# A change to a kernel

A Trainium2 kernel in raw Bass. Each change is traced through the code before it is run; then its result is given, and at the end why.

## The inputs

From the reference program:

~~~python
kernel_name = 'mk_adaln_attn_ffn_d1_seqx_r8_3b5f33'
~~~

The reference program's inputs, by name, type and shape:

~~~text
x: float32 [32, 128, 128]
cond_512: float32 [32, 64]
L0_cond_weight: float32 [128, 128]
L0_cond_bias: float32 [128]
L0_cond_affine_w: float32 [128, 64]
L0_cond_affine_b: float32 [128]
L0_attn_Wq: float32 [128, 1024]
L0_attn_Wk: float32 [128, 256]
L0_attn_Wv: float32 [128, 256]
L0_attn_Wpost: float32 [1024, 128]
L0_cond2_k_aff_w: float32 [128, 64]
L0_cond2_k_aff_b: float32 [128]
L0_cond2_k_w: float32 [128, 128]
L0_cond2_k_b: float32 [128]
L0_cond2_o_aff_w: float32 [128, 64]
L0_cond2_o_aff_b: float32 [128]
L0_cond2_o_w: float32 [128, 128]
L0_cond2_o_b: float32 [128]
L0_ffn_gate_w: float32 [8, 128]
L0_ffn_W1: float32 [8, 128, 128]
L0_ffn_b1: float32 [8, 128]
L0_ffn_W2: float32 [8, 128, 128]
L0_ffn_b2: float32 [8, 128]
~~~

## The kernel

This version passes the check below. Parts that the changes do not touch are left out, as marked.

~~~python
from contextlib import ExitStack
import numpy as np
import concourse.bass as bass
from concourse import mybir
F32 = mybir.dt.float32
BF16 = mybir.dt.bfloat16
I32 = mybir.dt.int32
ALU = mybir.AluOpType
ACT = mybir.ActivationFunctionType
AX = mybir.AxisListType
P = 128
BATCH = 32
TOKENS = BATCH * P
COND = 64
GROUPS, HPG, KEY = 4, 4, 64
HEADS = GROUPS * HPG
CHUNKS = HEADS * KEY // P
MH, MD = 16, 8
SHIFTS = MH // 2 + 1
EXPERTS = 8
CAP = int(1.25 * TOKENS / EXPERTS)
QUAD = 4
QUADS = BATCH // QUAD
CLAMP = 256.0
EPS = 1e-8
KEY_SCALE = 1.0 / KEY ** 0.5
MIX_SCALE = 1.0 / MD ** 0.5
EARLY, RECENT = range(BATCH - QUAD), range(BATCH - QUAD, BATCH)
LOOP_FROM, LOOP_TO = 4, BATCH - 2
def build(nc, xT, condT, aff_wT, aff_b, mod_wT, mod_b, wq, wk, wv, wpost, gate_wT,
          w1, b1T, w2, b2, out):
    ctx = ExitStack()
    with ctx:
        def sb(name, shape, dt=F32):
            return ctx.enter_context(nc.sbuf_tensor(name, shape, dt))
        def pb(name, shape, dt=F32):
            return ctx.enter_context(nc.psum_tensor(name, shape, dt))
        def sem(name):
            return ctx.enter_context(nc.semaphore(name))
# ... lines 40 to 50 left out
        modb_sb = sb("modb_sb", [P, 3])
        wq_sb = sb("wq_sb", [P, HEADS * KEY])
        wk_sb = sb("wk_sb", [P, GROUPS * KEY])
        wv_sb = sb("wv_sb", [P, GROUPS * KEY])
        wpost_sb = sb("wpost_sb", [P, CHUNKS, P])
        gate_sb = sb("gate_sb", [P, EXPERTS])
# ... lines 57 to 69 left out
        y_raw = sb("y_raw", [P, P])
        yT = sb("yT", [P, P])
        qT = sb("qT", [P, 2, HEADS, P])
        q16 = sb("q16", [P, 2, HEADS, P], BF16)
        k_one = sb("k_one", [P, 2, GROUPS, P])
        k16 = sb("k16", [P, 2, GROUPS, P], BF16)
        v1 = sb("v1", [P, 2, GROUPS, KEY + 1])
        row_max = sb("row_max", [P, P])
        neg_max = sb("neg_max", [P, P])
        prob = sb("prob", [P, 2, HPG, P])
        recip_den = sb("recip_den", [P, 2, HPG])
        att = sb("att", [P, HEADS, KEY])
        attT = sb("attT", [P, CHUNKS, P])
        x1s = sb("x1s", [P, P])
# ... lines 84 to 124 left out
        misc = [pb(f"misc{i}", [P, QUAD, P]) for i in range(3)]
# ... lines 126 to 128 left out
        def att_bank(g):
            return bank_a[g % 2][:, 0:HPG * (KEY + 1)].rearrange("p (w e) -> p w e", e=KEY + 1)
        s_ld_mod, s_ld_modw, s_ld_x0, s_ld_x, s_ld_qkv = (sem("ld_mod"), sem("ld_modw"), sem("ld_x0"),
                                                         sem("ld_x"), sem("ld_qkv"))
        s_ld_post, s_ld_ffn = sem("ld_post"), sem("ld_ffn")
        s_out = sem("out_written")
        s_const, s_blank, s_zero = sem("const"), sem("blank"), sem("zero")
        s_style_mm, s_style, s_sq, s_power_mm = sem("style_mm"), sem("style"), sem("sq"), sem("power_mm")
        s_power, s_root, s_demod = sem("power"), sem("root"), sem("demod")
        s_xs, s_y_mm, s_y_raw, s_yT, s_xy = sem("xs"), sem("y_mm"), sem("y_raw"), sem("yT"), sem("xy")
        s_q_mm, s_q, s_kv_mm, s_k, s_v = sem("q_mm"), sem("q"), sem("kv_mm"), sem("k"), sem("v")
        s_q16, s_k16 = sem("q16"), sem("k16")
        s_s_mm, s_max, s_t_mm, s_prob = sem("s_mm"), sem("max"), sem("t_mm"), sem("prob")
        s_av_mm, s_rden, s_att = sem("av_mm"), sem("rden"), sem("att")
# ... lines 143 to 158 left out
        ROUTE_STEPS = {}
        def n(b):
            return b + 1
        def need(eng, s, v):
            if not (isinstance(v, int) and v <= 0):
                eng.wait_ge(s, v)
        def has(b):
            return not isinstance(b, int) or 0 <= b < BATCH
        def bank_users(bank, s):
            a, c, h, d = s + 1, s - 1, s - 2, s - 3
            return ((("q0", a, [(s_q, 4 * a + 2)]), ("q1", a, [(s_q, 4 * a + 4)]),
                     ("kv", a, [(s_v, n(a)), (s_k, 2 * n(a))]), ("y", a + 1, [(s_y_raw, n(a + 1))])),
                    (("att0", c, [(s_attT, 2 * c + 1)]), ("neg", s, [(s_neg, n(s))]), ("kx", c, [(s_kxT, n(c))]),
                     ("kxn", c, [(s_kx2, n(c))]), ("o", d, [(s_tok, n(d))])),
                    (("att1", c, [(s_attT, 2 * c + 2)]), ("post", c, [(s_x1T, n(c))]), ("mix", d, [(s_mixT, n(d))])))[bank]
        def bank_free(eng, bank, s, use):
            now = bank_users(bank, s)
            at = [u[0] for u in now].index(use)
            for _, b, readers in (*reversed(now[:at]), *reversed(bank_users(bank, s - 1))):
                if has(b):
                    for sm, v in readers:
                        eng.wait_ge(sm, v)
                    return
        def slots(eng, slot):
            for s in range(-2, LOOP_FROM):
                slot(s, s % 2)
            with eng.Fori(LOOP_FROM // 2, LOOP_TO // 2) as two:
                slot(two * 2, 0)
                slot(two * 2 + 1, 1)
            for s in range(LOOP_TO, BATCH + 3):
                slot(s, s % 2)
        def s_is(s, number):
            return isinstance(s, int) and s == number
        def late(s):
            return isinstance(s, int) and s > BATCH
        def col(b):
            return bass.ds(b * P, P)
        block = ctx.enter_context(nc.Block())
        @block.vector
        def _(dve):
            V = nc.vector
            V.memset(ones[:, :], 1.0).then_inc(s_zero, 1)
            V.memset(b2_rows[:, :, :], 0.0).then_inc(s_zero, 1)
            V.memset(k_one[KEY:P, :, :, :], 0.0).then_inc(s_zero, 1)
            V.memset(k16[KEY:P, :, :, :], 0.0).then_inc(s_zero, 1)
            V.memset(qT[KEY:P, :, :, :], 0.0).then_inc(s_zero, 1)
            V.memset(q16[KEY:P, :, :, :], 0.0).then_inc(s_zero, 1)
            dve.wait_ge(s_zero, 3)
            V.memset(k_one[KEY:KEY + HEADS, :, :, :], 1.0).then_inc(s_zero, 1)
            V.memset(v1[:, :, :, :], 1.0).then_inc(s_zero, 1)
            V.memset(row_max[:, :], 0.0).then_inc(s_zero, 1)
            dve.wait_ge(s_ld_modw, 16)
            V.tensor_tensor(modw_sq[:, :, :], modw_sb[:, :, :], modw_sb[:, :, :], ALU.mult).then_inc(s_sq, 1)
            dve.wait_ge(s_style, 3)
            V.tensor_tensor(style_sq[:, :, :], style[:, :, :], style[:, :, :], ALU.mult).then_inc(s_sq, 1)
            dve.wait_ge(s_power_mm, 1)
            V.tensor_scalar(power[:, :, :], misc[1][:, 0, 0:3 * BATCH].rearrange("p (m b) -> p m b", m=3),
                            EPS, None, ALU.add).then_inc(s_power, 1)
            dve.wait_ge(s_root, 1)
            V.reciprocal(inv_root[:, :, :], root[:, :, :]).then_inc(s_demod, 1)
            dve.wait_ge(s_demod, 1)
            V.tensor_tensor(newton[:, :, :], inv_root[:, :, :], inv_root[:, :, :], ALU.mult).then_inc(s_demod, 1)
            dve.wait_ge(s_demod, 2)
            V.tensor_tensor(newton[:, :, :], newton[:, :, :], power[:, :, :], ALU.mult).then_inc(s_demod, 1)
            dve.wait_ge(s_demod, 3)
            V.tensor_scalar(newton[:, :, :], newton[:, :, :], -0.5, 1.5, ALU.mult, ALU.add).then_inc(s_demod, 1)
            dve.wait_ge(s_demod, 4)
            V.tensor_tensor(demod[:, :, :], newton[:, :, :], inv_root[:, :, :], ALU.mult).then_inc(s_demod, 1)
            dve.wait_ge(s_zero, 9)
            def group_max(s, g):
                dve.wait_ge(s_s_mm, 4 * s + g + 1)
                need(dve, s_neg_mm, n(s - 1))
                V.tensor_reduce(row_max[:, KEY + HPG * g:KEY + HPG * (g + 1)], bank_s[:, :, :], AX.X,
                                ALU.max).then_inc(s_max, 1)
            def invert(s, g):
                dve.wait_ge(s_av_mm, 4 * s + g + 1)
                need(dve, s_att, 4 * s + g - 1)
                V.reciprocal(recip_den[:, g % 2, :].unsqueeze(2), att_bank(g)[:, :, KEY:KEY + 1]).then_inc(s_rden, 1)
            def normalise(s, g):
                need(dve, s_attT_mm, 2 * n(s - 1))
                dve.wait_ge(s_rden, 4 * s + g + 1)
                V.tensor_tensor(att[:, HPG * g:HPG * (g + 1), :], att_bank(g)[:, :, 0:KEY],
                                recip_den[:, g % 2, :].unsqueeze(2).to_broadcast([P, HPG, KEY]),
                                ALU.mult).then_inc(s_att, 1)
            steps = [0]
            def step(ins):
                steps[0] += 1
                ins.then_inc(s_rt, 1)
                dve.wait_ge(s_rt, steps[0])
                return steps[0]
            def over_e(t):
                return t.unsqueeze(2).to_broadcast([P, t.shape[1], EXPERTS])
            def over_t(t, tiles=range(BATCH)):
                return t[:, :].unsqueeze(1).to_broadcast([P, len(tiles), EXPERTS])
            def part(t, tiles):
                return t[:, tiles[0]:tiles[-1] + 1]
            def first_choice(tiles):
                lg, rs, cd, fi = (part(t, tiles) for t in (logits, rest, cand, first))
                top, key_ = part(r_max, tiles), part(r_key, tiles)
                step(V.tensor_reduce(top, lg, AX.X, ALU.max))
                ROUTE_STEPS["exp", tiles[0]] = step(V.tensor_tensor(rs, lg, over_e(top), ALU.subtract))
                step(V.scalar_tensor_tensor(out=cd, in0=rs, scalar=0.0, in1=over_t(rank8, tiles),
                                            op0=ALU.is_equal, op1=ALU.mult))
                step(V.tensor_reduce(key_, cd, AX.X, ALU.max))
                step(V.tensor_tensor(fi, over_t(rank8, tiles), over_e(key_), ALU.is_equal))
            def second_choice(tiles, exps):
                rs, cd, fi, ch, gt = (part(t, tiles) for t in (rest, cand, first, chosen, gates))
                top, key_ = part(r_max, tiles), part(r_key, tiles)
                dve.wait_ge(s_rt_exp, exps)
                step(V.scalar_tensor_tensor(out=rs, in0=fi, scalar=-2.0, in1=gt, op0=ALU.mult, op1=ALU.add))
                step(V.tensor_reduce(top, rs, AX.X, ALU.max))
                step(V.tensor_tensor(cd, rs, over_e(top), ALU.is_equal))
                step(V.tensor_tensor(cd, cd, over_t(rank8, tiles), ALU.mult))
                step(V.tensor_reduce(key_, cd, AX.X, ALU.max))
                step(V.tensor_tensor(ch, over_t(rank8, tiles), over_e(key_), ALU.is_equal))
                step(V.tensor_tensor(ch, ch, fi, ALU.add))
            def slot(s, j):
                a, c, h, d = s + 1, s - 1, s - 2, s - 3
                A, B, C, H, D = has(a), has(s), has(c), has(h), has(d)
                ja, jc, jh, jd = 1 - j, 1 - j, j, 1 - j
                if A:
                    dve.wait_ge(s_yT, n(a))
                    V.tensor_tensor(x_all[:, col(a)], x_all[:, col(a)], yT[:, :], ALU.add).then_inc(s_xy, 1)
                if B:
                    group_max(s, 3)
                if D:
                    dve.wait_ge(s_weight, n(d))
                    need(dve, s_mix, n(d - 1))
                    V.tensor_tensor(mix_lo[:, :, :].rearrange("p r (h e) -> p r h e", e=MD),
                                    weight[:, jd, 0:MH // 2, :].unsqueeze(3).to_broadcast([P, MH // 2, MH, MD]),
                                    bass.AP(kx2, jd * 2 * P, [[4 * P, P], [MD, MH // 2], [MD, MH], [1, MD]]),
                                    ALU.mult).then_inc(s_lo, 1)
                if D:
                    V.tensor_reduce(h_den[:, :], weight[:, jd, :, :].rearrange("p r h -> p h r"), AX.X,
                                    ALU.add).then_inc(s_hden, 1)
                    dve.wait_ge(s_lo, 4 * d + 1)
                    V.tensor_tensor(mix_lo[:, 0:4, :], mix_lo[:, 0:4, :], mix_lo[:, 4:8, :], ALU.add).then_inc(s_lo, 1)
                if C:
                    dve.wait_ge(s_post_mm, n(c))
                    dve.wait_ge(s_xy, n(c))
                    V.tensor_tensor(x_all[:, col(c)], misc[2][:, 0, :], x_all[:, col(c)], ALU.add).then_inc(s_x1T, 1)
                if D:
                    dve.wait_ge(s_hden, n(d))
                    V.reciprocal(h_rden[:, :], h_den[:, :]).then_inc(s_hrden, 1)
                    dve.wait_ge(s_lo, 4 * d + 2)
# ... lines 304 to 306 left out
                def mixed():
                    if D:
                        dve.wait_ge(s_lo, 4 * d + 4)
                        dve.wait_ge(s_hi, 4 * d + 4)
                        V.tensor_tensor(mix_sum[:, :], mix_lo[:, 0, :], mix_hi[:, 0, :], ALU.add).then_inc(s_msum, 1)
                        dve.wait_ge(s_hrden, n(d))
                        dve.wait_ge(s_msum, n(d))
                        need(dve, s_mixT_mm, n(d - 1))
                        V.tensor_tensor(mix[:, :].rearrange("p (h e) -> p h e", e=MD),
                                        mix_sum[:, :].rearrange("p (h e) -> p h e", e=MD),
                                        h_rden[:, :].unsqueeze(2).to_broadcast([P, MH, MD]), ALU.mult).then_inc(s_mix, 1)
                def head_scores():
# ... lines 319 to 336 left out
                    if H:
                        dve.wait_ge(s_hmax, n(h))
                        need(dve, s_weight, n(h - 1))
                        V.tensor_tensor(shifted[:, :, :], score[:, :, 0:MH],
                                        h_max[:, :].unsqueeze(1).to_broadcast([P, MH, MH]),
                                        ALU.subtract).then_inc(s_shifted, 1)
                if s_is(s, BATCH + 2):
                    dve.wait_ge(s_log, 1)
                    dve.wait_ge(s_const, 3)
                    first_choice(EARLY)
                if late(s):
                    head_scores()
                    mixed()
                    if s == BATCH + 2:
                        second_choice(EARLY, 1)
                else:
                    mixed()
                    head_scores()
                if A:
                    dve.wait_ge(s_k, 2 * n(a))
                    need(dve, s_s_mm, 4 * n(a - 2))
                    V.tensor_copy(k16[0:KEY, ja, :, :], k_one[0:KEY, ja, :, :]).then_inc(s_k16, 1)
                if B:
                    invert(s, 0)
# ... lines 361 to 364 left out
                if A:
                    group_max(a, 0)
                if B:
                    normalise(s, 1)
                if A:
                    group_max(a, 1)
                if B:
                    invert(s, 2)
                if B:
                    normalise(s, 2)
                if A:
                    group_max(a, 2)
                if B:
                    invert(s, 3)
                if B:
                    normalise(s, 3)
                if has(a + 1):
                    dve.wait_ge(s_y_raw, n(a + 1))
                    need(dve, s_kv_mm, n(a))
                    need(dve, s_xy, n(a))
                    V.tensor_scalar(yT[:, :], y_raw[:, :], CLAMP, -CLAMP, ALU.min, ALU.max).then_inc(s_yT, 1)
            slots(dve, slot)
            dve.wait_ge(s_log, 2)
# ... lines 388 to 433 left out
        def _(sp):
            for t, src in ((cond_sb[:, :], condT), (affw_sb[:, :, :], aff_wT), (affb_sb[:, :], aff_b),
                           (modb_sb[:, :], mod_b)):
                sp.dma_start(t, src).then_inc(s_ld_mod, 16)
            sp.dma_start(modw_sb[:, :, :], mod_wT).then_inc(s_ld_modw, 16)
            half = TOKENS // 2
            sp.dma_start(x_all[:, 0:QUAD * P], xT[:, 0:QUAD * P]).then_inc(s_ld_x0, 16)
            sp.dma_start(wk_sb[:, :], wk).then_inc(s_ld_qkv, 16)
            sp.dma_start(wv_sb[:, :], wv).then_inc(s_ld_qkv, 16)
            sp.dma_start(wq_sb[:, :], wq).then_inc(s_ld_qkv, 16)
            sp.dma_start(x_all[:, QUAD * P:half], xT[:, QUAD * P:half]).then_inc(s_ld_x, 16)
            sp.dma_start(x_all[:, half:TOKENS], xT[:, half:TOKENS]).then_inc(s_ld_x, 16)
            sp.dma_start(wpost_sb[:, :, :], wpost.rearrange("(c k) n -> k c n", k=P)).then_inc(s_ld_post, 16)
            sp.dma_start(gate_sb[:, :], gate_wT).then_inc(s_ld_post, 16)
            sp.dma_start(w1_sb[:, :, :], w1.rearrange("e h f -> h e f")).then_inc(s_ld_ffn, 16)
            sp.dma_start(w2_sb[:, :, :], w2.rearrange("e h f -> h e f")).then_inc(s_ld_ffn, 16)
            sp.dma_start(b1_sb[:, :], b1T).then_inc(s_ld_ffn, 16)
            sp.wait_ge(s_zero, 2)
            for i in range(P // EXPERTS):
                sp.dma_start(b2_rows[i * EXPERTS:(i + 1) * EXPERTS, i, :], b2).then_inc(s_ld_ffn, 16)
            sp.wait_ge(s_rt, ROUTE_STEPS["n"])
            before_last = sp.value_load(n_run[0:1, 1:2], min_val=1, max_val=EXPERTS - 1)
            for q in range(QUADS):
                sp.wait_ge(s_e, before_last * (QUADS * QUAD) + (q + 3) * QUAD)
                sp.dma_start(out[q * QUAD * P:(q + 1) * QUAD * P, :].rearrange("(t p) c -> p t c", p=P),
                             acc_all[:, q * QUAD:(q + 1) * QUAD, :]).then_inc(s_out, 16)
            sp.wait_ge(s_out, 16 * QUADS)
        @block.tensor
        def _(pe):
            mm = nc.tensor.matmul
            pe.wait_ge(s_ld_mod, 64)
            for m in range(3):
                last = mm(misc[0][:, 0, m * BATCH:(m + 1) * BATCH], affw_sb[:, m, :], cond_sb[:, :],
                          start=(m == 0), stop=True, skip_group_check=True)
            last.then_inc(s_style_mm, 1)
            pe.wait_ge(s_sq, 2)
            for m in range(3):
                last = mm(misc[1][:, 0, m * BATCH:(m + 1) * BATCH], modw_sq[:, m, :], style_sq[:, m, :],
                          start=(m == 0), stop=True, skip_group_check=True)
            last.then_inc(s_power_mm, 1)
            pe.wait_ge(s_power, 1)
            pe.wait_ge(s_const, 1)
            pe.wait_ge(s_ld_qkv, 48)
            def scores(s, j, g):
                need(pe, s_max, 4 * s + g)
                pe.wait_ge(s_q16, 2 * s + g // 2 + 1)
                for w in range(HPG):
                    last = mm(bank_s[:, w, :], q16[:, j, HPG * g + w, :], k16[:, j, g, :],
                              start=(w == 0), stop=True, skip_group_check=True)
                last.then_inc(s_s_mm, 1)
            def scores_t(s, j, g):
                need(pe, s_prob, 4 * s + g - 1)
                pe.wait_ge(s_own, 4 * s + g + 1)
                mm(bank_t[g % 2][:, :, :], k_one[:, j, g, :], qT[:, j, HPG * g:HPG * (g + 1), :],
                   start=True, stop=True).then_inc(s_t_mm, 1)
            def attend(s, j, g):
                pe.wait_ge(s_prob, 4 * s + g + 1)
                need(pe, s_att, 4 * s + g - 1)
                for w in range(HPG):
                    last = mm(att_bank(g)[:, w, :], prob[:, g % 2, w, :], v1[:, j, g, :],
                              start=(w == 0), stop=True, skip_group_check=True)
                last.then_inc(s_av_mm, 1)
            def queries(b, half):
                for c in range(4 * half, 4 * half + 4):
                    last = mm(misc[0][:, c % 4, :], wq_sb[:, c * P:(c + 1) * P], yT[:, :],
                              start=(c % 4 == 0), stop=True, skip_group_check=True)
                last.then_inc(s_q_mm, 1)
            def att_transpose(b, half):
                pe.wait_ge(s_att, 4 * b + 2 * half + 2)
                for c in range(4 * half, 4 * half + 4):
                    last = nc.tensor.transpose(misc[1 + half][:, c % 4, :],
                                               att[:, 2 * c:2 * c + 2, :].rearrange("p h e -> p (h e)"),
                                               ident[:, :])
                last.then_inc(s_attT_mm, 1)
            half_early = len(EARLY) // 2
            def gate_logits(tiles):
                bank = bank_s if tiles[0] in EARLY else misc[0]
                pe.wait_ge(s_tok, tiles[-1] + 1)
                for b in tiles:
                    last = mm(bank[:, :, :].rearrange("p w f -> p (w f)")[:, b * EXPERTS:(b + 1) * EXPERTS],
                              tok_all[:, col(b)], gate_sb[:, :], start=(b in (EARLY[0], RECENT[0])), stop=True, skip_group_check=True)
                last.then_inc(s_log_mm, 1)
            def x1_transpose(quads):
                pe.wait_ge(s_x1T, BATCH)
                for q in quads:
                    need(pe, s_x1n, q - 3)
                    for t in range(QUAD):
                        last = nc.tensor.transpose(bank_x[q % 4][:, t, :], x_all[:, col(q * QUAD + t)], ident[:, :])
                    last.then_inc(s_x1n_mm, 1)
            def slot(s, j):
                a, c, h, d = s + 1, s - 1, s - 2, s - 3
                A, B, C, H, D = has(a), has(s), has(c), has(h), has(d)
                ja = 1 - j
                if s_is(s, BATCH + 1):
                    gate_logits(EARLY[half_early:])
                if s_is(s, BATCH + 2):
                    gate_logits(RECENT[:-1])
                if C:
                    bank_free(pe, 1, s, "att0")
                    att_transpose(c, 0)
                if B:
                    scores(s, j, 3)
                if C:
                    bank_free(pe, 2, s, "att1")
                    att_transpose(c, 1)
                if A:
                    pe.wait_ge(s_yT, n(a))
                    queries(a, 0)
                if B:
                    bank_free(pe, 1, s, "neg")
                    pe.wait_ge(s_max, 4 * s + 4)
                    nc.tensor.transpose(misc[1][:, 0, :], row_max[:, :], ident[:, :]).then_inc(s_neg_mm, 1)
                if C:
                    if isinstance(s, int) and c == 0:
                        pe.wait_ge(s_ld_post, 32)
                    pe.wait_ge(s_attT, 2 * n(c))
                    for k in range(CHUNKS):
                        last = mm(misc[2][:, 0, :], wpost_sb[:, k, :], attT[:, k, :],
                                  start=(k == 0), stop=(k == CHUNKS - 1))
                    last.then_inc(s_post_mm, 1)
                if B:
                    scores_t(s, j, 0)
                if A:
                    bank_free(pe, 0, s, "q1")
                    queries(a, 1)
                if C:
                    bank_free(pe, 1, s, "kx")
                    pe.wait_ge(s_x1s, n(c))
                    mm(misc[1][:, 0, :], modw_sb[:, 1, :], x1s[:, :], start=True, stop=True).then_inc(s_kx_mm, 1)
                if B:
                    scores_t(s, j, 1)
                if C:
                    pe.wait_ge(s_kxT, n(c))
                    nc.tensor.transpose(misc[1][:, 0, :], kxT[:, :], ident[:, :]).then_inc(s_kxn_mm, 1)
                if D:
                    bank_free(pe, 2, s, "mix")
                    pe.wait_ge(s_mix, n(d))
                    nc.tensor.transpose(misc[2][:, 0, :], mix[:, :], ident[:, :]).then_inc(s_mixT_mm, 1)
                if B:
                    attend(s, j, 0)
                if A:
                    bank_free(pe, 0, s, "kv")
                    for i in range(2):
                        mm(misc[0][:, i, :], wk_sb[:, i * P:(i + 1) * P], yT[:, :],
                           start=(i == 0), stop=True, skip_group_check=True)
                    mm(misc[0][:, 2:4, :].rearrange("p a f -> p (a f)"), yT[:, :], wv_sb[:, :], start=False,
                       stop=True, skip_group_check=True).then_inc(s_kv_mm, 1)
                if D:
                    bank_free(pe, 1, s, "o")
                    pe.wait_ge(s_mixT, n(d))
                    mm(misc[1][:, 0, :], modw_sb[:, 2, :], mixT[:, :], start=True, stop=True).then_inc(s_o_mm, 1)
                if B:
                    scores_t(s, j, 2)
                if B:
                    attend(s, j, 1)
                if A:
                    pe.wait_ge(s_k16, n(a))
                    scores(a, ja, 0)
                if B:
                    scores_t(s, j, 3)
                if A:
                    scores(a, ja, 1)
                if B:
                    attend(s, j, 2)
                if A:
                    scores(a, ja, 2)
                if B:
                    attend(s, j, 3)
                if has(a + 1):
                    bank_free(pe, 0, s, "y")
                    pe.wait_ge(s_xs, n(a + 1))
                    mm(misc[0][:, 0, :], modw_sb[:, 0, :], xs[:, j, :], start=True, stop=True).then_inc(s_y_mm, 1)
                if s_is(s, BATCH):
                    pe.wait_ge(s_max, 4 * BATCH)
                    gate_logits(EARLY[:half_early])
                if s_is(s, BATCH + 2):
                    gate_logits(RECENT[-1:])
                    x1_transpose(range(QUADS // 2))
            slots(pe, slot)
            pe.wait_ge(s_log, 2)
            pe.wait_ge(s_rt, ROUTE_STEPS["count"])
            mm(misc[0][:, 0, 0:EXPERTS], ones[:, :], count[:, :], start=True, stop=True).then_inc(s_cnt_mm, 1)
            x1_transpose(range(QUADS // 2, QUADS))
            pe.wait_ge(s_rt, ROUTE_STEPS["gates"])
            for i in range(2):
                src = gates[:, i * 16:(i + 1) * 16, :].rearrange("p t e -> p (t e)")
                last = nc.tensor.transpose(misc[1][:, i, :], src, ident[:, :])
            last.then_inc(s_gT_mm, 1)
            pe.wait_ge(s_gT, 1)
            pe.wait_ge(s_x1n, QUADS)
            pe.wait_ge(s_ld_ffn, 16 * (3 + P // EXPERTS))
            for q in range(QUADS):
                need(pe, s_b2, q - len(bank_b) + 1)
                i = q * QUAD
                mm(bank_b[q % len(bank_b)], gatesT[:, i // 16, :],
                   b2_rows[:, i % 16:i % 16 + QUAD, :],
                   start=True, stop=True).then_inc(s_b2_mm, 1)
            def hidden(q, i):
                mm(bank_t[i][:, :, :], w1_now[:, :], tok_all[:, bass.ds(q * QUAD * P, QUAD * P)],
                   start=True, stop=True).then_inc(s_h_mm, 1)
            def output(k, q, i):
                pe.wait_ge(s_w2_now, k + 1)
                pe.wait_ge(s_h, k * QUADS + q + 1)
                pe.wait_ge(s_e, (k * QUADS + q + 1) * QUAD)
                for t in range(QUAD):
                    last = mm(bank_e[i][:, t, :], hT[:, i, t * P:(t + 1) * P],
                              w2_run[:, bass.ds(k, 1), :].rearrange("p a f -> p (a f)"),
                              start=(t == 0), stop=True, skip_group_check=True)
                last.then_inc(s_e_mm, 1)
            pe.wait_ge(s_tok, BATCH)
            pe.wait_ge(s_rt, ROUTE_STEPS["n"])
# ... lines 645 to 651 left out
                        output(k, two * 2 + i, i)
                        hidden(two * 2 + (2 + i), i)
                for i in range(2):
                    output(k, QUADS - 2 + i, i)
                pe.wait_ge(s_w1, k + 2)
                for i in range(2):
                    hidden(i, i)
        @block.scalar
        def _(act):
            def f(out_, in_, func=ACT.Copy, **kw):
                return nc.scalar.activation(out_, in_, func, **kw)
            act.wait_ge(s_ld_mod, 64)
            act.wait_ge(s_style_mm, 1)
            gains = (1.0 / COND ** 0.5, 1.0, 1.0)
            for m in range(3):
                f(style[:, m, :], misc[0][:, 0, m * BATCH:(m + 1) * BATCH], ACT.Identity,
                  bias=affb_sb[:, m:m + 1], scale=gains[m]).then_inc(s_style, 1)
            act.wait_ge(s_power, 1)
            f(root[:, :, :], power[:, :, :], ACT.Sqrt).then_inc(s_root, 1)
            act.wait_ge(s_demod, 5)
            act.wait_ge(s_zero, 9)
            def exp_scores(s, g):
                act.wait_ge(s_t_mm, 4 * s + g + 1)
                need(act, s_av_mm, 4 * s + g - 1)
                f(prob[:, g % 2, :, :], bank_t[g % 2][:, :, :], ACT.Exp, scale=KEY_SCALE).then_inc(s_prob, 1)
            def copy_q(b, j, half):
                act.wait_ge(s_q_mm, 2 * b + half + 1)
                need(act, s_t_mm, 4 * n(b - 2))
                need(act, s_q16, n(b - 2))
                for par in range(2):
                    f(qT[0:KEY, j, HEADS // 2 * half + par:HEADS // 2 * (half + 1):2, :],
                      misc[0][par * KEY:(par + 1) * KEY, :, :]).then_inc(s_q, 1)
            def copy_att(b, half):
                need(act, s_post_mm, n(b - 1))
                act.wait_ge(s_attT_mm, 2 * b + half + 1)
                f(attT[:, 4 * half:4 * half + 4, :], misc[1 + half][:, :, :]).then_inc(s_attT, 1)
            def route_exp(tiles):
                act.wait_ge(s_rt, ROUTE_STEPS["exp", tiles[0]])
                f(gates[:, tiles[0]:tiles[-1] + 1, :], rest[:, tiles[0]:tiles[-1] + 1, :], ACT.Exp).then_inc(s_rt_exp, 1)
            def copy_logits(tiles, products):
                act.wait_ge(s_log_mm, products)
                bank = bank_s if tiles[0] in EARLY else misc[0]
                cols = slice(tiles[0] * EXPERTS, (tiles[-1] + 1) * EXPERTS)
                f(logits[:, tiles[0]:tiles[-1] + 1, :].rearrange("p t e -> p (t e)"),
                  bank[:, :, :].rearrange("p w f -> p (w f)")[:, cols]).then_inc(s_log, 1)
            def copy_x1(quads):
                for q in quads:
                    act.wait_ge(s_x1n_mm, q + 1)
                    f(acc_all[:, q * QUAD:(q + 1) * QUAD, :], bank_x[q % 4]).then_inc(s_x1n, 1)
            def narrow_q(b, j, half):
                act.wait_ge(s_q, 4 * b + 2 * half + 2)
                need(act, s_s_mm, 4 * n(b - 2))
                heads = slice(HEADS // 2 * half, HEADS // 2 * (half + 1))
                f(q16[0:KEY, j, heads, :], qT[0:KEY, j, heads, :]).then_inc(s_q16, 1)
            def slot(s, j):
                a, c, h, d = s + 1, s - 1, s - 2, s - 3
                A, B, C, H, D = has(a), has(s), has(c), has(h), has(d)
                ja, jc, jh, jd = 1 - j, 1 - j, j, 1 - j
                def head_weights():
                    if H:
                        act.wait_ge(s_shifted, n(h))
                        need(act, s_mix, n(h - 2))
                        need(act, s_hi, 4 * n(h - 2))
                        f(weight[:, jh, :, :], shifted[:, :, :], ACT.Exp, scale=MIX_SCALE).then_inc(s_weight, 1)
                if s_is(s, BATCH + 2):
                    copy_logits(EARLY, 2)
                    route_exp(EARLY)
# ... lines 719 to 723 left out
                if B:
                    act.wait_ge(s_neg_mm, n(s))
                    need(act, s_own, 4 * n(s - 1))
                    f(neg_max[KEY:KEY + HEADS, :], misc[1][KEY:KEY + HEADS, 0, :], scale=-1.0).then_inc(s_neg, 1)
                if A:
                    copy_q(a, ja, 0)
# ... lines 730 to 744 left out
                    copy_q(a, ja, 1)
                if B:
                    exp_scores(s, 1)
                if C:
                    act.wait_ge(s_kxn_mm, n(c))
                    need(act, s_lo, 4 * n(c - 2))
                    need(act, s_hi, 4 * n(c - 2))
                    f(kx2[:, jc, :].rearrange("p (r f) -> p r f", r=2),
                      misc[1][:, 0:1, :].to_broadcast([P, 2, P])).then_inc(s_kx2, 1)
                if D:
                    act.wait_ge(s_mixT_mm, n(d))
                    need(act, s_o_mm, n(d - 1))
                    act.wait_ge(s_style, 3)
                    f(mixT[:, :], misc[2][:, 0, :], scale=style[:, 2, bass.ds(d, 1)]).then_inc(s_mixT, 1)
                if A:
                    act.wait_ge(s_kv_mm, n(a))
                    need(act, s_t_mm, 4 * n(a - 2))
                    need(act, s_k16, n(a - 2))
                    for src in range(2):
                        f(k_one[0:KEY, ja, src:GROUPS:2, :],
                          misc[0][src * KEY:(src + 1) * KEY, 0:2, :]).then_inc(s_k, 1)
                if A:
                    narrow_q(a, ja, 1)
                if not late(s):
                    head_weights()
                if A:
                    need(act, s_av_mm, 4 * n(a - 2))
                    f(v1[:, ja, :, 0:KEY],
                      misc[0][:, 2:4, :].rearrange("p a (g e) -> p (a g) e", e=KEY)).then_inc(s_v, 1)
                if B:
                    exp_scores(s, 2)
                if D:
                    act.wait_ge(s_o_mm, n(d))
                    act.wait_ge(s_demod, 5)
                    f(tok_all[:, col(d)], misc[1][:, 0, :], ACT.Identity, scale=demod[:, 2, bass.ds(d, 1)],
                      bias=modb_sb[:, 2:3]).then_inc(s_tok, 1)
                if B:
                    exp_scores(s, 3)
                if has(a + 1):
                    act.wait_ge(s_y_mm, n(a + 1))
                    need(act, s_yT, n(a))
                    act.wait_ge(s_demod, 5)
                    f(y_raw[:, :], misc[0][:, 0, :], ACT.Identity, scale=demod[:, 0, bass.ds(a + 1, 1)],
                      bias=modb_sb[:, 0:1]).then_inc(s_y_raw, 1)
                if s_is(s, BATCH + 2):
                    copy_logits(RECENT, 4)
            slots(act, slot)
            route_exp(RECENT)
            copy_x1(range(QUADS))
            act.wait_ge(s_gT_mm, 1)
            f(gatesT[:, :, :], misc[1][:, 0:2, :]).then_inc(s_gT, 1)
            def set_expert(k, e):
                f(gate_run[:, bass.ds(k, 1), :].rearrange("p a t -> p (a t)"),
                  gates[:, :, bass.ds(e, 1)].rearrange("p t a -> p (t a)")).then_inc(s_gate_now, 1)
                f(w2_run[:, bass.ds(k, 1), :], w2_sb[:, bass.ds(e, 1), :]).then_inc(s_w2_now, 1)
            def set_hidden(e):
                f(b1_now[:, :], b1_sb[:, bass.ds(e, 1)]).then_inc(s_b1, 1)
                f(w1_now[:, :], w1_sb[:, bass.ds(e, 1), :].rearrange("p a f -> p (a f)")).then_inc(s_w1, 1)
            def relu(count, i):
                act.wait_ge(s_h_mm, count)
                f(hT[:, i, :], bank_t[i][:, :, :].rearrange("p t f -> p (t f)"), ACT.Relu,
                  bias=b1_now[:, :]).then_inc(s_h, 1)
# ... lines 807 to 817 left out
                set_expert(k + 1, e)
                with act.Fori(0, QUADS // 2 - 1) as two:
                    for i in range(2):
                        relu(k * QUADS + two * 2 + (3 + i), i)
                act.wait_ge(s_h, k * QUADS + QUADS)
                act.wait_ge(s_demod, 5)
                set_hidden(e)
                act.wait_ge(s_b1, k + 2)
                for i in range(2):
                    relu(k * QUADS + (QUADS + 1 + i), i)
        @block.gpsimd
        def _(pool):
            G = nc.gpsimd
            G.memset(ident[:, :], 0.0).then_inc(s_blank, 1)
            G.memset(own_head[:, :], 0.0).then_inc(s_blank, 1)
            pool.wait_ge(s_blank, 2)
            G.affine_select(out=ident[:, :], in_=ident[:, :], compare_op=ALU.not_equal, fill=1.0, base=0,
                            pattern=[[-1, P]], channel_multiplier=1).then_inc(s_const, 1)
            G.affine_select(out=own_head[:, :], in_=own_head[:, :], compare_op=ALU.not_equal, fill=1.0, base=-KEY,
                            pattern=[[-1, HEADS]], channel_multiplier=1).then_inc(s_const, 1)
            pool.wait_ge(s_style, 3)
            def slot(s, j):
                a, c, h, d = s + 1, s - 1, s - 2, s - 3
                A, B, C, H, D = has(a), has(s), has(c), has(h), has(d)
                ja, jc, jh, jd = 1 - j, 1 - j, j, 1 - j
                def xs_of(b, jb):
                    need(pool, s_y_mm, n(b - 2))
                    pool.wait_ge(s_style, 3)
                    G.tensor_tensor(xs[:, jb, :], x_all[:, col(b)],
                                    style[:, 0, bass.ds(b, 1)].to_broadcast([P, P]), ALU.mult).then_inc(s_xs, 1)
                if D:
                    pool.wait_ge(s_weight, n(d))
                    need(pool, s_msum, n(d - 1))
                    G.tensor_tensor(mix_hi[:, :, :].rearrange("p r (h e) -> p r h e", e=MD),
                                    weight[:, jd, MH // 2:MH, :].unsqueeze(3).to_broadcast([P, MH // 2, MH, MD]),
                                    bass.AP(kx2, jd * 2 * P + MD * MH // 2,
                                            [[4 * P, P], [MD, MH // 2], [MD, MH], [1, MD]]),
                                    ALU.mult).then_inc(s_hi, 1)
                    for i, r in enumerate((4, 2, 1)):
                        pool.wait_ge(s_hi, 4 * d + i + 1)
                        G.tensor_tensor(mix_hi[:, 0:r, :], mix_hi[:, 0:r, :], mix_hi[:, r:2 * r, :],
                                        ALU.add).then_inc(s_hi, 1)
                if B:
                    pool.wait_ge(s_neg, n(s))
                    pool.wait_ge(s_const, 2)
                    rows = slice(KEY, KEY + HEADS)
                    if D:
                        pool.wait_ge(s_hi, 4 * n(d))
                    else:
                        pool.wait_ge(s_xs, n(s + 1))
                    for g in range(GROUPS):
                        need(pool, s_own, 4 * s + g)
                        need(pool, s_t_mm, 4 * n(s - 2))
                        heads = slice(HPG * g, HPG * (g + 1))
                        G.tensor_tensor(qT[rows, j, heads, :],
                                        neg_max[rows, :].unsqueeze(1).to_broadcast([HEADS, HPG, P]),
                                        own_head[rows, heads].unsqueeze(2).to_broadcast([HEADS, HPG, P]),
                                        ALU.mult).then_inc(s_own, 1)
                    pool.wait_ge(s_own, 4 * s + 4)
                if C:
                    pool.wait_ge(s_kx2, n(c))
                    need(pool, s_score, n(c - 1))
                    G.tensor_tensor(pair[:, :, :],
                                    bass.AP(kx2, jc * 2 * P, [[4 * P, P], [0, SHIFTS], [1, P]]),
                                    bass.AP(kx2, jc * 2 * P, [[4 * P, P], [MD, SHIFTS], [1, P]]),
                                    ALU.mult).then_inc(s_pair, 1)
                if isinstance(s, int) and s == -2:
                    pool.wait_ge(s_ld_x0, 16)
                if isinstance(s, int) and s + 2 == QUAD:
                    pool.wait_ge(s_ld_x, 32)
                if has(s + 2):
                    xs_of(s + 2, j)
                if isinstance(s, int) and s == 0:
                    for e in range(EXPERTS):
                        G.memset(index8[:, e:e + 1], float(e))
                        last = G.memset(rank8[:, e:e + 1], float(EXPERTS - e))
                    last.then_inc(s_const, 1)
                    pool.wait_ge(s_const, 3)
            slots(pool, slot)
_INS = ("xT", "condT", "aff_wT", "aff_b", "mod_wT", "mod_b", "wq", "wk", "wv", "wpost", "gate_wT",
        "w1", "b1T", "w2", "b2")
def kernel(x, cond_512, L0_cond_weight, L0_cond_bias, L0_cond_affine_w, L0_cond_affine_b, L0_attn_Wq,
# ... lines 900 to 915 left out
    arrays = {k: np.ascontiguousarray(v) for k, v in arrays.items()}
    nc = bacc.Bacc("TRN2", target_bir_lowering=False, num_devices=1)
    ins = [nc.dram_tensor(f"in_{k}", arrays[k].shape, mybir.dt.from_np(arrays[k].dtype),
                          kind="ExternalInput").ap() for k in _INS]
    out = nc.dram_tensor("out", (TOKENS, P), F32, kind="ExternalOutput").ap()
    build(nc, *ins, out)
    result = run_bass_kernel_spmd(nc, [{f"in_{k}": arrays[k] for k in _INS}], core_ids=[0])
    return result.results[0]["out"].reshape(BATCH, P, P)
~~~

## The check

Each version is built for the chip and then run in the instruction-level simulator with its race detector on. The run must end, and the outputs must be finite and agree with the reference within bounds. A version can fail by a data race, a semaphore race, a deadlock, NaN or inf, wrong values, a read of memory that it has not written, or a refusal by the build. The simulator fills memory that was never written with NaN and refuses most reads of bytes that still belong to an earlier tile.

## Change 1, to the kernel above

~~~diff
--- before.py
+++ after.py
@@ -193,6 +193,8 @@
             return isinstance(s, int) and s > BATCH
         def col(b):
             return bass.ds(b * P, P)
+        def qkv_bank(b, use):
+            return misc[("q0", "q1", "kv").index(use)] if s_is(b, 0) else misc[0]
         block = ctx.enter_context(nc.Block())
         @block.vector
         def _(dve):
@@ -201,8 +203,6 @@
             V.memset(b2_rows[:, :, :], 0.0).then_inc(s_zero, 1)
             V.memset(k_one[KEY:P, :, :, :], 0.0).then_inc(s_zero, 1)
             V.memset(k16[KEY:P, :, :, :], 0.0).then_inc(s_zero, 1)
-            V.memset(qT[KEY:P, :, :, :], 0.0).then_inc(s_zero, 1)
-            V.memset(q16[KEY:P, :, :, :], 0.0).then_inc(s_zero, 1)
             dve.wait_ge(s_zero, 3)
             V.memset(k_one[KEY:KEY + HEADS, :, :, :], 1.0).then_inc(s_zero, 1)
             V.memset(v1[:, :, :, :], 1.0).then_inc(s_zero, 1)
@@ -224,7 +224,7 @@
             V.tensor_scalar(newton[:, :, :], newton[:, :, :], -0.5, 1.5, ALU.mult, ALU.add).then_inc(s_demod, 1)
             dve.wait_ge(s_demod, 4)
             V.tensor_tensor(demod[:, :, :], newton[:, :, :], inv_root[:, :, :], ALU.mult).then_inc(s_demod, 1)
-            dve.wait_ge(s_zero, 9)
+            dve.wait_ge(s_zero, 7)
             def group_max(s, g):
                 dve.wait_ge(s_s_mm, 4 * s + g + 1)
                 need(dve, s_neg_mm, n(s - 1))
@@ -276,11 +276,11 @@
                 a, c, h, d = s + 1, s - 1, s - 2, s - 3
                 A, B, C, H, D = has(a), has(s), has(c), has(h), has(d)
                 ja, jc, jh, jd = 1 - j, 1 - j, j, 1 - j
+                if B:
+                    group_max(s, 3)
                 if A:
                     dve.wait_ge(s_yT, n(a))
                     V.tensor_tensor(x_all[:, col(a)], x_all[:, col(a)], yT[:, :], ALU.add).then_inc(s_xy, 1)
-                if B:
-                    group_max(s, 3)
                 if D:
                     dve.wait_ge(s_weight, n(d))
                     need(dve, s_mix, n(d - 1))
@@ -494,8 +494,9 @@
                               start=(w == 0), stop=True, skip_group_check=True)
                 last.then_inc(s_av_mm, 1)
             def queries(b, half):
+                bank = qkv_bank(b, ("q0", "q1")[half])
                 for c in range(4 * half, 4 * half + 4):
-                    last = mm(misc[0][:, c % 4, :], wq_sb[:, c * P:(c + 1) * P], yT[:, :],
+                    last = mm(bank[:, c % 4, :], wq_sb[:, c * P:(c + 1) * P], yT[:, :],
                               start=(c % 4 == 0), stop=True, skip_group_check=True)
                 last.then_inc(s_q_mm, 1)
             def att_transpose(b, half):
@@ -551,11 +552,12 @@
                         last = mm(misc[2][:, 0, :], wpost_sb[:, k, :], attT[:, k, :],
                                   start=(k == 0), stop=(k == CHUNKS - 1))
                     last.then_inc(s_post_mm, 1)
+                if A:
+                    if not s_is(a, 0):
+                        bank_free(pe, 0, s, "q1")
+                    queries(a, 1)
                 if B:
                     scores_t(s, j, 0)
-                if A:
-                    bank_free(pe, 0, s, "q1")
-                    queries(a, 1)
                 if C:
                     bank_free(pe, 1, s, "kx")
                     pe.wait_ge(s_x1s, n(c))
@@ -572,11 +574,13 @@
                 if B:
                     attend(s, j, 0)
                 if A:
-                    bank_free(pe, 0, s, "kv")
+                    if not s_is(a, 0):
+                        bank_free(pe, 0, s, "kv")
+                    bank = qkv_bank(a, "kv")
                     for i in range(2):
-                        mm(misc[0][:, i, :], wk_sb[:, i * P:(i + 1) * P], yT[:, :],
+                        mm(bank[:, i, :], wk_sb[:, i * P:(i + 1) * P], yT[:, :],
                            start=(i == 0), stop=True, skip_group_check=True)
-                    mm(misc[0][:, 2:4, :].rearrange("p a f -> p (a f)"), yT[:, :], wv_sb[:, :], start=False,
+                    mm(bank[:, 2:4, :].rearrange("p a f -> p (a f)"), yT[:, :], wv_sb[:, :], start=False,
                        stop=True, skip_group_check=True).then_inc(s_kv_mm, 1)
                 if D:
                     bank_free(pe, 1, s, "o")
@@ -669,7 +673,8 @@
             act.wait_ge(s_power, 1)
             f(root[:, :, :], power[:, :, :], ACT.Sqrt).then_inc(s_root, 1)
             act.wait_ge(s_demod, 5)
-            act.wait_ge(s_zero, 9)
+            act.wait_ge(s_zero, 7)
+            act.wait_ge(s_blank, 4)
             def exp_scores(s, g):
                 act.wait_ge(s_t_mm, 4 * s + g + 1)
                 need(act, s_av_mm, 4 * s + g - 1)
@@ -680,7 +685,7 @@
                 need(act, s_q16, n(b - 2))
                 for par in range(2):
                     f(qT[0:KEY, j, HEADS // 2 * half + par:HEADS // 2 * (half + 1):2, :],
-                      misc[0][par * KEY:(par + 1) * KEY, :, :]).then_inc(s_q, 1)
+                      qkv_bank(b, ("q0", "q1")[half])[par * KEY:(par + 1) * KEY, :, :]).then_inc(s_q, 1)
             def copy_att(b, half):
                 need(act, s_post_mm, n(b - 1))
                 act.wait_ge(s_attT_mm, 2 * b + half + 1)
@@ -762,7 +767,7 @@
                     need(act, s_k16, n(a - 2))
                     for src in range(2):
                         f(k_one[0:KEY, ja, src:GROUPS:2, :],
-                          misc[0][src * KEY:(src + 1) * KEY, 0:2, :]).then_inc(s_k, 1)
+                          qkv_bank(a, "kv")[src * KEY:(src + 1) * KEY, 0:2, :]).then_inc(s_k, 1)
                 if A:
                     narrow_q(a, ja, 1)
                 if not late(s):
@@ -770,7 +775,7 @@
                 if A:
                     need(act, s_av_mm, 4 * n(a - 2))
                     f(v1[:, ja, :, 0:KEY],
-                      misc[0][:, 2:4, :].rearrange("p a (g e) -> p (a g) e", e=KEY)).then_inc(s_v, 1)
+                      qkv_bank(a, "kv")[:, 2:4, :].rearrange("p a (g e) -> p (a g) e", e=KEY)).then_inc(s_v, 1)
                 if B:
                     exp_scores(s, 2)
                 if D:
@@ -835,6 +840,10 @@
                             pattern=[[-1, P]], channel_multiplier=1).then_inc(s_const, 1)
             G.affine_select(out=own_head[:, :], in_=own_head[:, :], compare_op=ALU.not_equal, fill=1.0, base=-KEY,
                             pattern=[[-1, HEADS]], channel_multiplier=1).then_inc(s_const, 1)
+            pool.wait_ge(s_const, 2)
+            G.memset(q16[KEY:P, :, :, :], 0.0).then_inc(s_blank, 1)
+            G.memset(qT[KEY:P, :, :, :], 0.0).then_inc(s_blank, 1)
+            pool.wait_ge(s_blank, 4)
             pool.wait_ge(s_style, 3)
             def slot(s, j):
                 a, c, h, d = s + 1, s - 1, s - 2, s - 3
~~~

### Trace

1. The diff, hunk by hunk.
- `qkv_bank(b, use)` is new: for the Python integer 0 it gives misc[0], misc[1] or misc[2] for q0, q1, kv; otherwise misc[0].
- DVE loses the zero memsets of `qT[KEY:P]` and `q16[KEY:P]`; the DVE and ACT waits on s_zero go from 9 to 7.
- DVE slot: `group_max(s, 3)` now precedes the add into `x_all[:, col(a)]`.
- PE: `queries` writes through `qkv_bank`; `queries(a, 1)` moves before `scores_t(s, j, 0)`; both bank_free calls are skipped when a is 0; the kv products use `qkv_bank(a, "kv")`.
- ACT: new `act.wait_ge(s_blank, 4)`; copies to qT, k_one and v1 read through `qkv_bank`.
- Pool: wait s_const 2, two memsets incrementing s_blank, wait s_blank 4.

2. Which trips take the new banks? `slots` starts with integers s=-2..3, so a=0 occurs only at s=-1. In the Fori, s is an expression and `s_is` gives False, so misc[0] is used. Writer and reader call the same function with the same b: `queries(a, 1)` with `copy_q(a, ja, 1)`, kv with the s_k and s_v copies. The names agree.

3. Counts. DVE now increments s_zero by ones, b2_rows, k_one, k16 (4), then k_one ones, v1, row_max (3): 7 in all. `dve.wait_ge(s_zero, 3)` still covers k_one, the third. SP's `wait_ge(s_zero, 2)` still covers b2_rows, the second. s_blank: 2 early, then 2 more, giving 4. Printed waits are 2 and 4, all increments coming from Pool, and the third is issued only after `pool.wait_ge(s_blank, 2)` has passed. Consistent.

4. Do readers of q16 rows 64..127 follow the Pool memset? PE `scores(0, 0, 0)` waits s_q16 >= 1; that comes from ACT `narrow_q`, issued after `act.wait_ge(s_blank, 4)`. Ordered. k16's memset is covered the same way by ACT's wait for s_zero 7. For qT, `scores_t` waits s_own, incremented by Pool after `pool.wait_ge(s_blank, 4)`. Pool's own writes to qT[64:80] also follow that wait. Rows 80..127 keep zeros. Operands are SBUF, bf16 and fp32, start partition 64, 64 partitions; no PSUM on Pool.

5. Startup cycle? ACT produces style (s_style 3) before waiting s_blank 4. Pool does the memsets before `pool.wait_ge(s_style, 3)` and they need only s_const 2, its own. No loop.

6. misc[1] at s=-1: previous user is the power product, read by DVE with `.then_inc(s_power, 1)`; PE did `pe.wait_ge(s_power, 1)`. So q1 of tile 0 may be written there without bank_free. misc[2] has no earlier printed user. misc[0]: y of tile 0 was written in slot -2, read by ACT to y_raw, clamped to yT; PE waits s_yT 1 before `queries(0, 0)`. Clean.

7. Who overwrites misc[1] next, and has ACT read q1? Slot -1 has no bank 1 user (c, s, d all negative). At s=0, `bank_free(pe, 1, 0, "neg")` looks at att0 with c=-1 and at slot -1's users: none exist, so it emits no wait and knows nothing of q1. The transpose then writes misc[1]. But in slot -1 PE runs `scores(0, ja, 2)`, waiting s_q16 >= 0+1+1 = 2. That increment is `narrow_q(0, ., 1)`, behind `act.wait_ge(s_q, 4)`, and s_q reaches 4 only after both halves' copies, the last two reading misc[1]. The read is ordered before the write by a wait on PE itself.

8. Same question for misc[2], tile 0's kv. Next user is att1 at s=1 with c=0; `bank_free(pe, 2, 1, "att1")` finds nobody in slot 0 (c=-1, d=-3) and waits nothing. PE in slot -1 passed `bank_free(pe, 0, -1, "y")`: reversed first entry is kv with b=0, giving waits s_v >= 1 and s_k >= 2. These are exactly the readers of misc[2]. Ordered.

9. Then does y of tile 1, written to misc[0] after that same call, follow the q0 copies of misc[0]? The call waits only kv's readers, now in another bank. The s_v copy is issued after `narrow_q(0, ., 1)`, whose `wait_ge(s_q, 4)` ACT passed. So s_v >= 1 implies s_q >= 4, q0's two copies included. Held by a wait and not merely by queue order.

10. Could banks collide in time during slot -1? PE writes misc[1] while ACT reads misc[0], and misc[2] while ACT reads misc[1]. Each is [128, 4, 128] fp32, 2048 bytes per partition, one bank each; the PSUM page puts the collision at bank and quadrant, so separate banks are safe. ACT reads q1 after s_q_mm 2, kv after s_kv_mm 1. Accumulation bits: `start` on c=4 and on i=0 clears the whole new bank over 128 partitions; wv with start=False then overwrites columns 256..511. Correct values.

11. Slot 0, a=1: q0 goes to misc[0]; PE waits s_yT 2, which follows s_y_raw 2. `bank_free(pe, 0, 0, "q1")` waits s_q 4*1+2 = 6, counting 4 from tile 0 and 2 from q0. kv waits s_q 8. Normal pattern resumes.

12. Does moving `queries(a, 1)` ahead of `scores_t(s, j, 0)` close a cycle? At s=10, PE waits s_q >= 46. ACT must run the neg copy (s_neg_mm 11, issued earlier on PE), then `copy_q(11, ., 0)`: s_q_mm 23 issued, s_t_mm 4*n(9)=40, from slot 9, s_q16 10. None needs scores_t of slot 10. exp_scores(10, 0) needs that product, itself behind s_own and s_neg, so it cannot sit in unseen lines 719 to 723 ahead of the neg copy; `copy_q` follows that directly. For s=31, A is false and nothing moves. s=30 is like the middle trip. Pool's s_own chain needs s_neg 11 and s_weight of slot 9: already on their way.

13. DVE reorder: `group_max(s, 3)` waits s_s_mm 4s+4. PE's `scores(s, j, 3)` comes before `pe.wait_ge(s_yT, n(a))` and needs s_max 4s+3 and s_q16 2s+2, both from the slot before; att_transpose(c, 0) before it needs s_att 4c+2, also earlier, and s_tok from slot s-1. No link to s_xy n(a). The add still precedes the yT rewrite, which keeps `need(dve, s_xy, n(a))`, and x1's add keeps s_xy n(c). yT's PE readers end with kv; the clamp waits s_kv_mm n(a), and q1 is still before kv on PE. The two swapped instructions touch different memory: row_max and bank_s, against x_all and yT.

14. head_scores, lines 361 to 364 and 730 to 744 are partly or wholly left out; exp_scores(s, 0) is treated above.

15. Weighing: the riskiest new access is the unguarded transpose at s=0 into misc[1] over tile 0's second query half, since bank_users does not know of it. It is closed by `pe.wait_ge(s_q16, 2 * s + g // 2 + 1)` together with narrow_q's wait on s_q; misc[2] is closed by the y call's s_v and s_k waits. The relocated memsets are closed by `act.wait_ge(s_blank, 4)`. No fault found on the printed lines; the forecast is a pass.

Verdict before the run: it passes the check (chance of passing: 90 in 100).

### Result

The version passed the check.

## Why change 1 passed

A near version failed with a data race:

~~~text
RaceCondition: Serialization hazard (Pool instruction with Q7 core 4 writing SBUF partitions 64-79 then Pool instruction with Q7 core 0 writing SBUF partitions 64-79): the earlier instruction is Pool instruction #9 and engine Pool is only synchronized with Pool instructions through #6 when the current instruction issues; two Q7 cores both reading, or both writing, the same 16 SBUF partitions at the same time can corrupt data and hang the Pool engine (seen on trn2 hardware). Make the Pool engine wait for the earlier instruction's completion before it issues the current one.
Earlier instruction:
[cut]
~~~

From that version to this one (the hunks that bear on the fault; 7 others are left out):

~~~diff
--- before.py
+++ after.py
@@ -835,4 +841,5 @@
             G.affine_select(out=own_head[:, :], in_=own_head[:, :], compare_op=ALU.not_equal, fill=1.0, base=-KEY,
                             pattern=[[-1, HEADS]], channel_multiplier=1).then_inc(s_const, 1)
+            pool.wait_ge(s_const, 2)
             G.memset(q16[KEY:P, :, :, :], 0.0).then_inc(s_blank, 1)
             G.memset(qT[KEY:P, :, :, :], 0.0).then_inc(s_blank, 1)
~~~

The risky place is the Pool prologue. Both `affine_select` calls start at partition 0 and reach past partition 79 (`own_head[rows, heads]` is read up to there; the declarations are left out), so core 4 writes partitions 64-79. `G.memset(q16[KEY:P, :, :, :], 0.0)` starts at partition 64; cores are counted from the operand's start, so core 0 writes 64-79. The buffers differ, but the message's rule concerns two Q7 cores both writing the same 16 partitions, not the same bytes.

The added `pool.wait_ge(s_const, 2)` makes Pool wait for both selects before the memset issues. The near version lacks that line, and its run reports this: core 4, then core 0, on partitions 64-79, with Pool not synchronized with the earlier instruction. The message is cut before naming the pair, but the added wait orders only the two selects, so the earlier instruction is an `affine_select`, and the first one after it that starts at partition 64 is the q16 memset. The earlier `pool.wait_ge(s_blank, 2)` covers only the first two memsets.

The q16 and qT memsets share start 64, hence one core map, and `pool.wait_ge(s_blank, 4)` closes them before the 128-partition work of the slots. The bank changes differ too, but the message concerns only Pool. They hold by the s_q16 wait for misc[1] and by the s_v and s_k waits for misc[2].

On a chip. No chip run of this version is shown, and a pass in the simulator leaves that open.

The trace in hindsight. The forecast was right. Steps 7 to 9 decided the PSUM part: s_q16 2, s_q 4, s_v 1 and s_k 2 recount correctly. The reasons are incomplete: step 5 names s_const 2 only as a wait that cannot deadlock, and step 4 looks at Pool's own writes only after s_blank 4. Neither asks whether core 4 of a select and core 0 of the q16 memset meet on partitions 64-79, so step 15's riskiest access is not the one that broke nearby. The result settles, for the simulator, the doubts about startup order, the reordered queries and the unguarded transpose into misc[1]. Step 12 argues about a call in left-out lines, and step 14 sets those lines aside.

To carry over. When a memset moves to Pool and starts at another partition than the Pool instructions before it, map each operand's cores from its own start and look for a wait on the earlier completion, even where the buffers differ.
